# A change to a kernel

A Trainium2 kernel in Tile for eight cores. Each change is traced through the code before it is run; then its result is given, and at the end why.

## The inputs

From the reference program:

~~~python
kernel_name = 'mk_hybrid_d1_jaxref_r4_7e269e'
~~~

The reference program's inputs, by name, type and shape, before any split over the cores:

~~~text
L0_attn_a_x: bfloat16 [2, 2048, 256]
L0_attn_a_W_attn: bfloat16 [256, 768]
L0_attn_a_W_proj: bfloat16 [256, 256]
L0_attn_b_Wq: bfloat16 [256, 256]
L0_attn_b_bq: bfloat16 [256]
L0_attn_b_Wk: bfloat16 [256, 256]
L0_attn_b_bk: bfloat16 [256]
L0_attn_b_Wv: bfloat16 [256, 256]
L0_attn_b_bv: bfloat16 [256]
L0_attn_b_Wo: bfloat16 [256, 256]
L0_attn_b_bo: bfloat16 [256]
L0_attn_b_gamma: bfloat16 [256]
L0_attn_b_beta: bfloat16 [256]
L0_ffn_w1: bfloat16 [1024, 256]
L0_ffn_b1: bfloat16 [1024]
L0_ffn_w2: bfloat16 [256, 1024]
L0_ffn_b2: bfloat16 [256]
~~~

## The kernel

This version passes the check below.

~~~python
import numpy as np
from concourse import bass, mybir
ALU = mybir.AluOpType
ACTF = mybir.ActivationFunctionType
AX = mybir.AxisListType
BF = mybir.dt.bfloat16
F32 = mybir.dt.float32
I32 = mybir.dt.int32
ALL = [list(range(8))]
EPS = 1e-5
SAFE = 1e30
NEG = -1e30
BACKLOG = 1.2
LAG = 1
def input_shard_spec():
    every = ("core_a", "core_b", "hbm")
    group = ("core_b", "hbm")
    return {
        "L0_attn_b_Wq": (None, group),
        "L0_attn_b_Wk": (None, group),
        "L0_attn_b_Wv": (None, group),
        "L0_attn_b_bq": (group,),
        "L0_attn_b_bk": (group,),
        "L0_attn_b_bv": (group,),
        "L0_ffn_w1": (every, None),
        "L0_ffn_w2": (every, None),
    }
def _decay_table():
    nums = np.linspace(0.0, 1.0, 512 - 16 + 1, dtype=np.float32)
    vals = 1.0 - np.power(nums, np.float32(1.0 / np.e))
    vals = np.concatenate([np.ones(15, np.float32), vals]).astype(np.float32)
    dist = np.arange(640)[None, :] - np.arange(128)[:, None]
    return np.where(dist >= 0, vals[np.clip(dist, 0, 511)], 0.0)
def _bf16(a):
    import ml_dtypes
    return np.ascontiguousarray(a.astype(ml_dtypes.bfloat16))
class Layer:
    pass
def kernel(tc, ins, outs):
    nc = tc.nc
    out = outs[0]
    x = ins["L0_attn_a_x"]
    key = np.arange(128)[:, None]
    qry = np.arange(128)[None, :]
    d_decay = nc.inline_tensor(_bf16(_decay_table()), name="c_decay")
    consts = np.concatenate(
        [
            np.eye(128),
            (qry >= key).astype(np.float32),
            ((qry - key) % 32 == 0) / 1024.0,
            np.where(qry >= key, 0.0, NEG),
            np.where(key >= qry, 0.0, NEG),
        ],
        axis=1,
    )
    d_consts = nc.inline_tensor(_bf16(consts), name="c_masks")
    pads = np.isin(np.arange(128) % 32, (16, 17)).astype(np.float32)[:, None]
    d_padk = nc.inline_tensor(pads, name="c_padk")
    with (
        tc.sbuf_pool(name="const", bufs=1) as cp,
        tc.sbuf_pool(name="big", bufs=1) as bp,
        tc.sbuf_pool(name="work", bufs=3) as wp,
        tc.sbuf_pool(name="probs", bufs=6) as pp,
        tc.psum_pool(name="ps_s", bufs=3) as ps_s,
        tc.psum_pool(name="ps_acc", bufs=1) as ps_acc,
        tc.psum_pool(name="ps_m", bufs=1) as ps_m,
    ):
        free_s = [True]
        mbank = ps_m.tile([128, 2, 256], F32, name="mbank")
        turn = [0]
        def mtile(shape, dt, name):
            if free_s[0]:
                return ps_s.tile(shape, dt, name=name, tag="s")
            turn[0] ^= 1
            a = mbank[0 : shape[0], turn[0], :]
            if dt is BF:
                a = a.bitcast(BF)
            a = a[:, 0 : int(np.prod(shape[1:]))]
            if len(shape) == 2:
                return a
            names = "abc"[: len(shape) - 1]
            return a.rearrange(
                f"p ({' '.join(names)}) -> p {' '.join(names)}",
                **{k: v for k, v in zip(names, shape[1:])},
            )
        pid = nc.sync.partition_id()
        x_own = cp.tile([128, 4, 256], BF, name="x_own")
        xsrc = [
            x[b].rearrange("(j c t) d -> c t j d", j=4, c=8)[bass.ds(pid, 1)].rearrange(
                "o t j d -> (o t) j d"
            )
            for b in range(2)
        ]
        for b in range(2):
            nc.sync.dma_start(
                out=x_own[64 * b : 64 * b + 64, 0, :], in_=xsrc[b][:, 0, :]
            )
        cst = cp.tile([128, 640], BF, name="cst")
        nc.scalar.dma_start(out=cst[:], in_=d_consts[:, :])
        decay2 = cp.tile([128, 512], BF, name="decay2")
        ident, tri, fold = cst[:, 0:128], cst[:, 128:256], cst[:, 256:384]
        tri2 = tri.rearrange("p (o q) -> p o q", o=1).broadcast_to([128, 2, 128])
        neg_kq, neg_qk = cst[:, 384:512], cst[:, 512:640]
        padk = cp.tile([128, 1], F32, name="padk")
        nc.scalar.dma_start(out=padk[:], in_=d_padk[:, :])
        A, B = Layer(), Layer()
        A.name, B.name = "A", "B"
        grp = pid % 4
        A.wc = cp.tile([128, 2, 3, 64], BF, name="wcA")
        wa = ins["L0_attn_a_W_attn"].rearrange("(a p) (s c) -> p a s c", p=128, s=3)
        for a in range(2):
            nc.sync.dma_start(
                out=A.wc[:, a, :, :], in_=wa[:, a, :, bass.ds(grp * 64, 64)]
            )
        for b in range(2):
            nc.sync.dma_start(
                out=x_own[64 * b : 64 * b + 64, 1:4, :], in_=xsrc[b][:, 1:4, :]
            )
        decay = cp.tile([128, 640], BF, name="decay")
        nc.scalar.dma_start(out=decay[:], in_=d_decay[:, :])
        nc.scalar.dma_start(out=decay2[:, 0:384], in_=d_decay[:, 0:384])
        nc.scalar.dma_start(out=decay2[:, 384:512], in_=d_decay[:, 0:128])
        w1s = cp.tile([128, 256], BF, name="w1s")
        nc.sync.dma_start(out=w1s[:], in_=ins["L0_ffn_w1"][:, :])
        w2s = cp.tile([128, 256], BF, name="w2s")
        for q in range(4):
            nc.sync.dma_start(
                out=w2s[32 * q : 32 * q + 32, :],
                in_=ins["L0_ffn_w2"][:, 256 * q : 256 * q + 256],
            )
        mhalf = cp.tile([128, 4], F32, name="mhalf")
        onesden = cp.tile([128, 32], BF, name="onesden")
        ones = cp.tile([128, 128], BF, name="ones")
        chk = cp.tile([128, 8], F32, name="chk")
        brow = cp.tile([128, 1536], BF, name="brow")
        yt = cp.tile([128, 16, 32], BF, name="yt")
        for L in (A, B):
            L.wqk = cp.tile([128, 2, 2, 4, 32], BF, name="wqk" + L.name)
            L.bias = cp.tile([128, 2], F32, name="bias" + L.name)
            L.qT = bp.tile([128, 2048], BF, name="qT" + L.name)
            L.kT = bp.tile([128, 2048], BF, name="kT" + L.name)
            L.v = bp.tile([128, 16, 4, 32], BF, name="v" + L.name)
            L.wo = cp.tile([128, 4, 256], BF, name="wo" + L.name)
        def cleared():
            nc.vector.memset(mhalf[:], -0.5)
            nc.gpsimd.memset(brow[:], 0.0)
            nc.gpsimd.memset(A.wo[:], 0.0)
            nc.gpsimd.memset(B.wo[:], 0.0)
            nc.vector.memset(A.wqk[:], 0.0)
            nc.vector.memset(onesden[:, 0:16], 0.0)
            nc.vector.memset(onesden[:, 16:32], 1.0)
            nc.vector.memset(A.bias[:, 0:1], 0.0)
            nc.vector.memset(A.v[:], 0.0)
            nc.vector.memset(ones[:], 1.0)
            nc.vector.memset(B.wqk[:], 0.0)
            nc.vector.memset(yt[:], 0.0)
        def padded_weights(L):
            for s in range(2):
                nc.vector.tensor_copy(
                    L.wqk[:, :, s, :, 0:16],
                    L.wc[:, :, s, :].rearrange("p a (h i) -> p a h i", h=4),
                )
        def stats_of(xs):
            n = len(xs)
            st = wp.tile([128, 4, 6], F32, name="st", bufs=4)
            mv = wp.tile([128, 4, 2], F32, name="mv", bufs=4)
            for i, v in enumerate(xs):
                nc.vector.bn_stats(st[:, i, :], v)
                nc.vector.bn_aggr(mv[:, i, :], st[:, i, :])
            r = wp.tile([128, 4], F32, name="rstd", bufs=4)
            ve = wp.tile([128, 4], F32, name="vareps", bufs=4)
            nc.vector.tensor_scalar(ve[:, 0:n], mv[:, 0:n, 1], EPS, None, op0=ALU.add)
            nc.gpsimd.tensor_tensor(r[:, 0:n], ve[:, 0:n], mhalf[:, 0:n], op=ALU.pow)
            return mv, r
        def normed(v, mv, r, i, dt=BF):
            z = wp.tile([128, 256], dt, name="z" + ("" if dt is BF else "f"))
            nc.vector.tensor_scalar(
                z[:], v, mv[:, i, 0:1], r[:, i : i + 1], op0=ALU.subtract, op1=ALU.mult
            )
            return z
        def transposed(zs):
            pt = mtile([128, len(zs), 2, 128], BF, "pt")
            for i, z in enumerate(zs):
                for a in range(2):
                    nc.tensor.transpose(pt[:, i, a, :], z[:, a * 128 : a * 128 + 128], ident)
            return pt
        def pause(t):
            if not free_s[0]:
                yield t
        def packed(zs, pt, evac=None):
            zv = zs.rearrange("p (b g) a t -> p b g a t", b=2)
            for b in range(2):
                src = pt[:, :, 64 * b : 64 * b + 64]
                if evac == "act" or b == 1 and evac == "both":
                    nc.scalar.copy(zv[:, b, 0], src)
                else:
                    nc.vector.tensor_copy(zv[:, b, 0], src)
            for b in range(2):
                (nc.gpsimd if evac == "act" else nc.vector).tensor_copy(
                    zv[:, b, 1:4].rearrange("p g a t -> p g (a t)"),
                    zv[:, b, 0:1]
                    .rearrange("p g a t -> p g (a t)")
                    .broadcast_to([128, 3, 128]),
                )
        def send_z(xs, tag):
            n = len(xs)
            mv, r = stats_of(xs)
            zs = bp.tile([128, n, 8, 2, 64], BF, name="zs" + tag, tag=f"zs{n}{tag[0]}")
            zr = bp.tile([128, n, 2, 8, 64], BF, name="zr" + tag, tag=f"zr{n}{tag[0]}")
            yield 0.45 * n + 0.9
            z = [normed(v, mv, r, i) for i, v in enumerate(xs)]
            yield 0.35 * n + 0.2
            for i in range(n):
                yield (
                    lambda: transposed([z[i]]),
                    lambda pt: packed(zs[:, i], pt[:, 0]),
                )
            with tc.collective(replica_groups=ALL, shared_outs=[zr[:]], sems=1) as cc:
                inc = 0
                for i in range(n):
                    inc += cc.remote_dma_broadcast_einops(
                        zr[:, i],
                        zs[:, i],
                        remote_sem=cc.sems[0],
                        rearrange="R p S a t -> S p a R t",
                    )
                cc.wait_inc(cc.sems[0], inc, acquire=[zr[:]])
            return zr
        def qkv(L, zr, i, j, first=False):
            w = 512 if first else 256
            def product(s, o, ps=None):
                if ps is None:
                    ps = mtile([128, w], F32, "psqk")
                for a in range(2):
                    nc.tensor.matmul(
                        ps,
                        lhsT=L.wqk[:, a, s].rearrange("p h i -> p (h i)"),
                        rhs=zr[:, i, a, o // 64 : (o + w) // 64],
                        start=a == 0,
                        stop=a == 1,
                    )
                return ps
            def biased(s, o, ps):
                d = (L.qT, L.kT)[s][:, j * 512 + o : j * 512 + o + w]
                if s == 0 and (first or L is A and j < 3):
                    nc.scalar.activation(
                        d, ps[:], ACTF.Identity, bias=L.bias[:, s : s + 1], scale=1.0
                    )
                else:
                    nc.vector.tensor_scalar(d, ps[:], L.bias[:, s : s + 1], None, op0=ALU.add)
            def values():
                pv = mtile([128, 4, 64], F32, "psv")
                for t in range(4):
                    for a in range(2):
                        nc.tensor.matmul(
                            pv[:, t, :],
                            lhsT=zr[:, i, a, 2 * t : 2 * t + 2, :].rearrange("p r t -> p (r t)"),
                            rhs=L.wc[:, a, 2, :],
                            start=a == 0,
                            stop=a == 1,
                        )
                return pv
            def kept(pv):
                o = L.v[:, 4 * j : 4 * j + 4, :, 0:16]
                src = pv[:].rearrange("p t (h i) -> p t h i", h=4)
                if L is A:
                    nc.vector.tensor_copy(o, src)
                else:
                    nc.vector.tensor_tensor(
                        o,
                        src,
                        bv_bc[:]
                        .rearrange("p (o h i) -> p o h i", o=1, h=4)
                        .broadcast_to([128, 4, 4, 16]),
                        op=ALU.add,
                    )
            for o in range(0, 512, w):
                for s in (1, 0) if first else (0, 1):
                    yield lambda ps=None: product(s, o, ps), lambda ps: biased(s, o, ps)
            yield values, kept
        def finish(acc, y, chk):
            T = wp.tile([128, 16, 32], F32, name="T", bufs=2)
            nc.vector.transpose(T[:].rearrange("p c i -> p (c i)"), acc)
            rec = wp.tile([128, 16], F32, name="rec")
            nc.vector.reciprocal(rec[:], T[:, :, 16])
            nc.vector.tensor_tensor(
                yt[:, :, 0:16],
                T[:, :, 0:16],
                rec[:].rearrange("p (c o) -> p c o", o=1).broadcast_to([128, 16, 16]),
                op=ALU.mult,
            )
            nc.vector.transpose(y[:], yt[:].rearrange("p c i -> p (c i)"))
            both = wp.tile([128, 16], F32, name="both")
            nc.vector.scalar_tensor_tensor(
                both[:], T[:, :, 16], 1.0, rec[:], op0=ALU.mult, op1=ALU.add, accum_out=chk
            )
        class Chunk:
            def __init__(self, L, qc, chk):
                self.L, self.qc, self.chk = L, qc, chk
                self.y = bp.tile([128, 512], BF, name=f"y{L.name}{qc}")
                d = 4 * qc
                tiles = [[k] for k in range(d)] + [[d], [d + 1, d + 3], [d + 2]]
                heavy = [t for t in tiles if t[0] >= d - 4 * (L is A)]
                light = [t for t in tiles if t not in heavy]
                order = sorted(
                    [((i + 0.5) / len(light), t) for i, t in enumerate(light)]
                    + [((i + 1.0) / len(heavy), t) for i, t in enumerate(heavy)]
                )
                self.units = [Unit(self, t) for _, t in order]
                self.units[0].first = self.units[-1].last = True
                assert self.units[0].segs[0].off == 0
        class Seg:
            pass
        class Unit:
            def __init__(self, c, kts):
                self.c, self.segs, self.w = c, [], 0
                self.first = self.last = False
                q0 = 4 * c.qc
                for kt in kts:
                    g = Seg()
                    g.kt, g.pos = kt, self.w
                    g.off = max(0, kt - q0) * 128
                    g.w = 512 - g.off
                    g.diag = kt >= q0
                    g.band, g.o = 0, 0
                    if c.L is A and kt >= q0 - 4:
                        g.o = 0 if g.diag else (q0 - kt) * 128
                        g.band = g.w if g.diag else min(512, 640 - g.o)
                    self.w += g.w
                    self.segs.append(g)
                self.diag = self.segs[0].diag
                self.band = sum(g.band for g in self.segs)
                self.S, self.P, self.PD = [None, None], [None, None], [None, None]
            def scores(self):
                L, c = self.c.L, self.c
                for p in range(2):
                    self.S[p] = ps_s.tile([128, 2, 512], F32, name="S", tag="s")
                for g in self.segs:
                    for h in range(4):
                        nc.tensor.matmul(
                            self.S[h // 2][:, h % 2, g.pos : g.pos + g.w],
                            lhsT=L.kT[32 * h : 32 * h + 32, g.kt * 128 : g.kt * 128 + 128],
                            rhs=L.qT[32 * h : 32 * h + 32, c.qc * 512 + g.off : c.qc * 512 + 512],
                            start=True,
                            stop=not (g.diag and L is A),
                        )
                    if g.diag and L is A:
                        for h in range(4):
                            nc.tensor.matmul(
                                self.S[h // 2][:, h % 2, g.pos : g.pos + 128],
                                lhsT=ident,
                                rhs=neg_kq,
                                start=False,
                                stop=True,
                            )
            def exp(self, p):
                w, n = self.w, self.band
                now[0] += 0.07 + w * 2 * 0.82e-3
                P = self.P[p] = pp.tile([128, 2, 512], BF, name="P")
                nc.scalar.activation(P[:, :, 0:w], self.S[p][:, :, 0:w], ACTF.Exp, scale=0.25)
                if self.diag and self.c.L is B:
                    busy(0.07 + 0.14 * len(self.segs))
                    for g in self.segs:
                        m = P[:, :, g.pos : g.pos + 128]
                        nc.vector.tensor_tensor(m, m, tri2, op=ALU.mult)
                if n:
                    busy(0.05 + n * 2 * 0.55e-3)
                    PD = self.PD[p] = pp.tile([128, 2, 512], BF, name="PD")
                    t = decay2 if len(self.segs) == 2 else decay[:, self.segs[0].o :]
                    nc.vector.tensor_tensor(
                        PD[:, :, 0:n],
                        P[:, :, 0:n],
                        t[:, 0:n].rearrange("p (o q) -> p o q", o=1).broadcast_to([128, 2, n]),
                        op=ALU.mult,
                    )
            def weigh(self):
                L, c = self.c.L, self.c
                if self.first:
                    c.acc = ps_acc.tile([128, 512], F32, name="acc", tag="acc")
                for g in self.segs:
                    last = self.last and g is self.segs[-1]
                    for h in range(4):
                        nc.tensor.matmul(
                            c.acc[32 * h : 32 * h + 32, g.off : 512],
                            lhsT=onesden[:] if L is A else L.v[:, g.kt, h, :],
                            rhs=self.P[h // 2][:, h % 2, g.pos : g.pos + g.w],
                            start=self.first,
                            stop=last and not g.band,
                            skip_group_check=True,
                        )
                    if g.band:
                        for h in range(4):
                            nc.tensor.matmul(
                                c.acc[32 * h : 32 * h + 32, g.off : g.off + g.band],
                                lhsT=L.v[:, g.kt, h, :],
                                rhs=self.PD[h // 2][:, h % 2, g.pos : g.pos + g.band],
                                start=False,
                                stop=last,
                                skip_group_check=True,
                            )
                if self.last:
                    busy(2.1)
                    finish(c.acc[:], c.y, c.chk)
        def shift_by_max(L, qc):
            for t in range(4):
                q0 = qc * 512 + t * 128
                M = wp.tile([128, 4, 32], BF, name="M", bufs=1)
                nc.vector.memset(M[:], 0.0)
                for h in range(4):
                    nb = q0 // 512 + 1
                    mx = wp.tile([128, 4], F32, name="mx", bufs=1)
                    for kb in range(nb):
                        w = min(512, q0 + 128 - kb * 512)
                        S = mtile([128, 512], F32, "Sm")
                        nc.tensor.matmul(
                            S[:, 0:w],
                            lhsT=L.qT[32 * h : 32 * h + 32, q0 : q0 + 128],
                            rhs=L.kT[32 * h : 32 * h + 32, kb * 512 : kb * 512 + w],
                            start=True,
                            stop=True,
                        )
                        T = wp.tile([128, 512], F32, name="Tm", bufs=1)
                        if kb == nb - 1:
                            if w > 128:
                                nc.vector.tensor_copy(T[:, 0 : w - 128], S[:, 0 : w - 128])
                            nc.vector.tensor_tensor(
                                T[:, w - 128 : w], S[:, w - 128 : w], neg_qk, op=ALU.add
                            )
                        else:
                            nc.vector.tensor_copy(T[:, 0:w], S[:, 0:w])
                        nc.vector.tensor_reduce(
                            mx[:, kb : kb + 1], T[:, 0:w], axis=AX.X, op=ALU.max
                        )
                    m = wp.tile([128, 1], F32, name="m1", bufs=1)
                    nc.vector.tensor_reduce(
                        m[:], mx[:, 0:nb], axis=AX.X, op=ALU.max, negate=True
                    )
                    nc.vector.tensor_copy(M[:, h, 16:17], m[:])
                    nc.vector.tensor_tensor(
                        M[:, h, 17:18], m[:], M[:, h, 16:17], op=ALU.subtract
                    )
                ps = mtile([128, 128], F32, "psM")
                nc.tensor.matmul(
                    ps[:],
                    lhsT=M[:].rearrange("p h i -> p (h i)"),
                    rhs=ident,
                    start=True,
                    stop=True,
                )
                nc.vector.tensor_tensor(
                    L.qT[:, q0 : q0 + 128], L.qT[:, q0 : q0 + 128], ps[:], op=ALU.add
                )
        def redo(c):
            L = c.L
            shift_by_max(L, c.qc)
            acc = wp.tile([128, 512], F32, name="acc_redo", bufs=1)
            nc.vector.memset(acc[:], 0.0)
            for u in [g for u in c.units for g in u.segs]:
                w, kt = u.w, u.kt
                P = wp.tile([128, 4, 512], BF, name="P_redo", bufs=1)
                for h in range(4):
                    S = mtile([128, 512], F32, "S_redo")
                    nc.tensor.matmul(
                        S[:, 0:w],
                        lhsT=L.kT[32 * h : 32 * h + 32, kt * 128 : kt * 128 + 128],
                        rhs=L.qT[32 * h : 32 * h + 32, c.qc * 512 + u.off : c.qc * 512 + 512],
                        start=True,
                        stop=not u.diag,
                    )
                    if u.diag:
                        nc.tensor.matmul(
                            S[:, 0:128], lhsT=ident, rhs=neg_kq, start=False, stop=True
                        )
                    nc.scalar.activation(P[:, h, 0:w], S[:, 0:w], ACTF.Exp, scale=0.25)
                pv = mtile([128, 512], F32, "pv_redo")
                for h in range(4):
                    nc.tensor.matmul(
                        pv[32 * h : 32 * h + 32, 0:w],
                        lhsT=onesden[:] if L is A else L.v[:, kt, h, :],
                        rhs=P[:, h, 0:w],
                        start=True,
                        stop=not u.band,
                        skip_group_check=True,
                    )
                if u.band:
                    n = u.band
                    PD = wp.tile([128, 4, 512], BF, name="PD_redo", bufs=1)
                    nc.vector.tensor_tensor(
                        PD[:, :, 0:n],
                        P[:, :, 0:n],
                        decay[:, u.o : u.o + n]
                        .rearrange("p (o q) -> p o q", o=1)
                        .broadcast_to([128, 4, n]),
                        op=ALU.mult,
                    )
                    for h in range(4):
                        nc.tensor.matmul(
                            pv[32 * h : 32 * h + 32, 0:n],
                            lhsT=L.v[:, kt, h, :],
                            rhs=PD[:, h, 0:n],
                            start=False,
                            stop=True,
                            skip_group_check=True,
                        )
                nc.vector.tensor_tensor(
                    acc[:, u.off : 512], acc[:, u.off : 512], pv[:, 0:w], op=ALU.add
                )
            c2 = wp.tile([128, 1], F32, name="c2", bufs=1)
            finish(acc[:], c.y, c2[:])
        def send_y(chunks, tag):
            n = len(chunks)
            yr = bp.tile([128, 8, n, 64], BF, name="yr" + tag, tag=f"yr{n}")
            with tc.collective(replica_groups=ALL, shared_outs=[yr[:]], sems=1) as cc:
                inc = 0
                for i, c in enumerate(chunks):
                    inc += cc.remote_dma_broadcast_einops(
                        yr[:, :, i],
                        c.y[:].rearrange("p (s t) -> p s t", s=8),
                        remote_sem=cc.sems[0],
                        rearrange="R p S t -> S p R t",
                    )
                cc.wait_inc(cc.sems[0], inc, acquire=[yr[:]])
            return yr
        def project(L, yr, i):
            ps = mtile([128, 256], F32, "pspr")
            for b in range(2):
                o = ps[64 * b : 64 * b + 64, :]
                if L is B:
                    nc.tensor.matmul(
                        o,
                        lhsT=ones[:, 0:64],
                        rhs=brow[:, 1280:1536],
                        start=True,
                        stop=False,
                        skip_group_check=True,
                    )
                for g in range(4):
                    nc.tensor.matmul(
                        o,
                        lhsT=yr[:, 4 * b + g, i, :],
                        rhs=L.wo[:, g, :],
                        start=g == 0 and L is A,
                        stop=g == 3,
                        skip_group_check=True,
                    )
            return ps
        def hidden(z_t, R0, n, bias):
            ph = mtile([128, n, 128], F32, "ph")
            for q in range(n):
                R = R0 + q
                if bias:
                    nc.tensor.matmul(
                        ph[:, q, :],
                        lhsT=brow[:, R * 128 : R * 128 + 128],
                        rhs=ones[:],
                        start=True,
                        stop=False,
                    )
                for a in range(2):
                    nc.tensor.matmul(
                        ph[:, q, :],
                        lhsT=wT[:, R, a * 128 : a * 128 + 128],
                        rhs=z_t[:, a, :],
                        start=a == 0 and not bias,
                        stop=a == 1,
                    )
            return ph
        def front(L, chunks, hp, tag, last=False):
            n = len(chunks)
            yield from pause(1.8)
            yr = send_y(chunks, L.name + tag)
            yield from pause(2.2 + 0.4 * n)
            for i, c in enumerate(chunks):
                c.xa = bp.tile([128, 256], F32, name=f"xa_{c.qc}", tag=f"xa_{c.qc}")
                if L is A:
                    yield (
                        lambda: project(L, yr, i),
                        lambda ps: nc.vector.tensor_tensor(
                            c.xa[:], x_own[:, c.qc, :], ps[:], op=ALU.add
                        ),
                    )
                    continue
                if last:
                    t = project(L, yr, i)
                else:
                    t = wp.tile([128, 256], F32, name="yo")
                    yield (
                        lambda: project(L, yr, i),
                        lambda ps: nc.vector.tensor_copy(t[:], ps[:]),
                    )
                mv, r = stats_of([t[:]])
                yield 1.4
                u = wp.tile([128, 256], F32, name="yn")
                nc.vector.scalar_tensor_tensor(
                    u[:], t[:], mv[:, 0, 0:1], gam[:], op0=ALU.subtract, op1=ALU.mult
                )
                nc.vector.scalar_tensor_tensor(
                    c.xa[:], u[:], r[:, 0:1], c.of_a.x2b[:], op0=ALU.mult, op1=ALU.add
                )
            mv, r = stats_of([c.xa[:] for c in chunks])
            yield 0.45 * n + 0.9
            z = [normed(c.xa[:], mv, r, i) for i, c in enumerate(chunks)]
            yield 0.35 * n + 0.2
            zt = wp.tile([128, 2, 2, 128], BF, name="zt", bufs=2)
            yield (
                lambda: transposed(z),
                lambda pt: nc.vector.tensor_copy(zt[:, 0:n], pt[:]),
            )
            yield 0.5
            while not have_w:
                yield 0.5
            if last:
                for R in (0, 4):
                    ph = hidden(zt[:, 0], R, 4, True)
                    nc.scalar.activation(hp[:, 0, R : R + 4, :], ph[:], ACTF.Gelu)
                return
            for i in range(n):
                for R in range(0, 8, 2):
                    yield (
                        lambda: hidden(zt[:, i], R, 2, False),
                        lambda ph: nc.vector.tensor_tensor(
                            hp[:, i, R : R + 2, :],
                            ph[:],
                            b1T[:, R : R + 2]
                            .rearrange("p (r o) -> p r o", o=1)
                            .broadcast_to([128, 2, 128]),
                            op=ALU.add,
                        ),
                    )
        def gelu(hp, n, tag):
            yield from pause(0.5)
            hT = bp.tile([128, n, 8, 128], BF, name="hT" + tag, tag=f"hT{n}")
            nc.scalar.activation(
                hT[:].rearrange("p n r t -> p (n r t)"),
                hp.rearrange("p n r t -> p (n r t)"),
                ACTF.Gelu,
            )
            now[0] += 2.56 + 0.85 * n
            return hT
        def back(chunks, outs_, hT):
            def product(i):
                po = mtile([128, 256], F32, "po")
                nc.tensor.matmul(
                    po[:], lhsT=ones[:], rhs=brow[:, 1024:1280], start=True, stop=False
                )
                for R in range(8):
                    nc.tensor.matmul(
                        po[:],
                        lhsT=hT[:, i, R, :],
                        rhs=wT[:, :, 256 + 32 * R : 256 + 32 * R + 32],
                        start=False,
                        stop=R == 7,
                    )
                return po
            for i, c in enumerate(chunks):
                yield (
                    lambda: product(i),
                    lambda po: nc.vector.tensor_tensor(outs_[i], c.xa[:], po[:], op=ALU.add),
                )
        def hidden_rows(n, tag):
            return bp.tile([128, n, 8, 128], BF, name="hp" + tag, tag=f"hp{n}")
        def end_a(chunks, hp, tag, last=False):
            for c in chunks:
                c.x2 = bp.tile([128, 256], F32, name=f"x2_{c.qc}", tag=f"x2_{c.qc}")
                c.x2b = bp.tile([128, 256], F32, name=f"x2b_{c.qc}", tag=f"x2b_{c.qc}")
            hT = hp if last else (yield from gelu(hp, len(chunks), "A" + tag))
            yield from back(chunks, [c.x2[:] for c in chunks], hT)
            zr = yield from send_z([c.x2[:] for c in chunks], "B" + tag)
            for c in chunks:
                nc.gpsimd.tensor_tensor(c.x2b[:], c.x2[:], bet[:], op=ALU.add)
            yield from pause(1.7 + 0.75 * len(chunks))
            while not have_b:
                yield 0.5
            for i, c in enumerate(chunks):
                yield from qkv(B, zr, i, c.qc)
                ready.add(c.qc)
        def end_b(chunks, hp, tag, flags=False, last=False):
            n = len(chunks)
            w = 258 if flags else 256
            x4 = bp.tile([128, n, w], BF, name="x4" + tag, tag=f"x4{n}")
            og = bp.tile([128, 8, n, w], BF, name="og" + tag, tag=f"og{n}")
            if flags:
                ok = wp.tile([128, 8], BF, name="ok", bufs=1)
                nc.vector.tensor_scalar(ok[:], chk[:], SAFE, None, op0=ALU.is_lt)
                with nc.allow_low_precision("counts up to eight"):
                    nc.vector.tensor_reduce(
                        x4[:, 0, 256:257], ok[:], axis=AX.X, op=ALU.add
                    )
                nc.vector.memset(x4[:, 0, 257:258], 0.0)
            hT = hp if last else (yield from gelu(hp, n, "B" + tag))
            yield from back(chunks, [x4[:, i, 0:256] for i in range(n)], hT)
            yield from pause(0.5)
            with tc.collective(replica_groups=ALL, shared_outs=[og[:]], sems=1) as cc:
                inc = 0
                for i in range(n):
                    inc += cc.remote_dma_broadcast_einops(
                        og[:, :, i], x4[:, i, :], remote_sem=cc.sems[0], repeat="R p f -> S p R f"
                    )
                cc.wait_inc(cc.sems[0], inc, acquire=[og[:]])
            for i, c in enumerate(chunks):
                j = c.qc
                for b in range(2):
                    eng = nc.scalar if free_s[0] and b == 1 else nc.sync
                    eng.dma_start(
                        out=out[b, j * 512 : j * 512 + 512, :].rearrange(
                            "(r t) d -> t r d", r=8
                        ),
                        in_=og[64 * b : 64 * b + 64, :, i, 0:256],
                    )
            return og
        def signs(w, tag):
            lt = wp.tile([128, 256], BF, name="lt" + tag, bufs=1)
            nc.vector.tensor_scalar(lt[:], w[:], 0.0, None, op0=ALU.is_lt)
            sg = wp.tile([128, 256], BF, name="sg" + tag, bufs=1)
            nc.vector.scalar_tensor_tensor(
                sg[:], w[:], 0.0, lt[:], op0=ALU.is_gt, op1=ALU.subtract
            )
            return sg
        def abs_sum(w, tag):
            al = wp.tile([128, 1], F32, name="al" + tag, bufs=1)
            nc.vector.tensor_reduce(
                al[:], w[:], axis=AX.X, op=ALU.add, apply_absolute_value=True
            )
            return al
        def run(gen):
            while True:
                try:
                    got = next(gen)
                    if isinstance(got, tuple):
                        got[1](got[0]())
                except StopIteration as e:
                    return e.value
        ENG = {
            mybir.EngineType.PE,
            mybir.EngineType.Activation,
            mybir.EngineType.DVE,
        }
        zrA = [
            bp.tile([128, 1, 2, 8, 64], BF, name=f"zrA{j}", tag=f"zrA{j}") for j in range(4)
        ]
        def early(j, mv, r, i, evac):
            z = normed(x_own[:, j, :], mv, r, i)
            pt = transposed([z])
            zs = bp.tile([128, 1, 8, 2, 64], BF, name=f"zsA{j}", tag=f"zsA{j}")
            packed(zs[:, 0], pt[:, 0], evac)
            return zs
        def sent(cc, sem, j, zs):
            return cc.remote_dma_broadcast_einops(
                zrA[j][:, 0], zs[:, 0], remote_sem=sem, rearrange="R p S a t -> S p a R t"
            )
        with tc.manual_schedule(engines=ENG | {mybir.EngineType.Pool}):
            cleared()
            with tc.collective(
                replica_groups=ALL, shared_outs=[zrA[0][:], zrA[1][:]], sems=2
            ) as cc:
                mv0, r0 = stats_of([x_own[:, 0, :]])
                nc.vector.tensor_copy(A.bias[:, 1:2], padk[:])
                padded_weights(A)
                zs0 = early(0, mv0, r0, 0, "both")
                inc0 = sent(cc, cc.sems[0], 0, zs0)
                mv1, r1 = stats_of([x_own[:, 1, :]])
                cc.wait_inc(cc.sems[0], inc0, acquire=[zrA[0][:]])
                zs1 = early(1, mv1, r1, 0, "both")
                inc1 = sent(cc, cc.sems[1], 1, zs1)
                first = qkv(A, zrA[0], 0, 0, first=True)
                for _ in range(2):
                    fill, empty = next(first)
                    empty(fill())
                mv2, r2 = stats_of([x_own[:, j, :] for j in (2, 3)])
                nc.gpsimd.memset(B.v[:], 1.0)
                cc.wait_inc(cc.sems[1], inc1, acquire=[zrA[1][:]])
        for n, o, c in (
            ("L0_ffn_b1", 0, 1024),
            ("L0_ffn_b2", 1024, 256),
            ("L0_attn_b_bo", 1280, 256),
        ):
            nc.sync.dma_start(
                out=brow[0:1, o : o + c], in_=ins[n].rearrange("(o c) -> o c", o=1)
            )
        for L, n in ((A, "L0_attn_a_W_proj"), (B, "L0_attn_b_Wo")):
            w = ins[n].rearrange("(g h i) d -> h i g d", g=4, h=4)
            for h in range(4):
                nc.sync.dma_start(out=L.wo[32 * h : 32 * h + 16, :, :], in_=w[h])
        B.wc = cp.tile([128, 2, 3, 64], BF, name="wcB")
        for s, n in enumerate(("q", "k", "v")):
            nc.sync.dma_start(
                out=B.wc[:, :, s, :],
                in_=ins["L0_attn_b_W" + n].rearrange("(a p) c -> p a c", p=128),
            )
        b_small = cp.tile([128, 2], BF, name="b_small")
        for s, n in enumerate(("q", "k")):
            bv = ins["L0_attn_b_b" + n].rearrange("(h i o) -> h i o", h=4, o=1)
            for h in range(4):
                nc.sync.dma_start(
                    out=b_small[32 * h : 32 * h + 16, s : s + 1], in_=bv[h]
                )
        bv_bc = cp.tile([128, 64], BF, name="bv_bc")
        gam = cp.tile([128, 256], BF, name="gam")
        bet = cp.tile([128, 256], BF, name="bet")
        for t, n, c in ((bv_bc, "bv", 64), (gam, "gamma", 256), (bet, "beta", 256)):
            nc.sync.dma_start(
                out=t[:],
                in_=ins["L0_attn_b_" + n].rearrange("(o c) -> o c", o=1).broadcast_to([128, c]),
            )
        wT = cp.tile([128, 8, 512], BF, name="wT")
        b1T = cp.tile([128, 8], F32, name="b1T")
        def ffn_weights():
            wsend = cp.tile([128, 512], BF, name="wsend")
            al2 = abs_sum(w2s, "2")
            parts = wp.tile([128, 4], BF, name="parts", bufs=1)
            rest = wp.tile([128, 2], F32, name="rest", bufs=1)
            nc.vector.tensor_copy(parts[:, 0:1], al2[:])
            nc.vector.tensor_tensor(rest[:, 0:1], al2[:], parts[:, 0:1], op=ALU.subtract)
            nc.vector.tensor_copy(parts[:, 1:2], rest[:, 0:1])
            nc.vector.tensor_tensor(
                rest[:, 1:2], rest[:, 0:1], parts[:, 1:2], op=ALU.subtract
            )
            nc.vector.tensor_copy(parts[:, 2:3], rest[:, 1:2])
            yield 1.0
            alpha2 = wp.tile([128, 1], F32, name="alpha2", bufs=1)
            def folded():
                ps = mtile([128, 4], F32, "ps_al")
                for k in range(3):
                    nc.tensor.matmul(
                        ps[:, 0:1],
                        lhsT=fold,
                        rhs=parts[:, k : k + 1],
                        start=k == 0,
                        stop=k == 2,
                    )
                return ps
            yield folded, lambda ps: nc.vector.tensor_copy(alpha2[:], ps[:, 0:1])
            al1 = abs_sum(w1s, "1")
            nc.vector.tensor_scalar(al1[:], al1[:], 1.0 / 256, None, op0=ALU.mult)
            s1 = signs(w1s, "1")
            nc.vector.tensor_scalar(s1[:], s1[:], al1[:, 0:1], None, op0=ALU.mult)
            yield 1.0
            yield (
                lambda: transposed([s1]),
                lambda p1: nc.vector.tensor_copy(
                    wsend[:, 0:256].rearrange("p (a c) -> p a c", a=2), p1[:, 0]
                ),
            )
            s2 = signs(w2s, "2")
            nc.vector.tensor_scalar(s2[:], s2[:], alpha2[:, 0:1], None, op0=ALU.mult)
            yield 1.0
            yield (
                lambda: transposed([s2]),
                lambda p2: nc.vector.tensor_copy(
                    wsend[:, 256:512].rearrange("p (q a d) -> p a q d", q=4, a=2),
                    p2[:, 0].rearrange("p a (q d) -> p a q d", q=4),
                ),
            )
            def biases():
                ps = mtile([128, 8], F32, "psb1")
                for R in range(8):
                    nc.tensor.matmul(
                        ps[:, R : R + 1],
                        lhsT=brow[:, R * 128 : R * 128 + 128],
                        rhs=ones[:, 0:1],
                        start=True,
                        stop=True,
                    )
                return ps
            yield biases, lambda ps: nc.vector.tensor_copy(b1T[:], ps[:])
            with tc.collective(replica_groups=ALL, shared_outs=[wT[:]], sems=1) as cc:
                inc = cc.remote_dma_broadcast_einops(
                    wT[:], wsend[:], remote_sem=cc.sems[0], repeat="R p f -> S p R f"
                )
                cc.wait_inc(cc.sems[0], inc, acquire=[wT[:]])
            yield from pause(3.0)
            have_w.append(True)
        def prepare_b():
            padded_weights(B)
            yield 0.75
            bz = cp.tile([128, 2], F32, name="bz")
            nc.vector.memset(bz[:], 0.0)
            for h in range(4):
                nc.vector.tensor_copy(
                    bz[32 * h : 32 * h + 16, :], b_small[32 * h : 32 * h + 16, :]
                )
            nc.vector.tensor_copy(B.bias[:, 0:1], bz[:, 0:1])
            nc.vector.tensor_add(B.bias[:, 1:2], bz[:, 1:2], padk[:])
            have_b.append(True)
        ready_a, ready, have_w, have_b = {0, 1}, set(), [], []
        now = [0.0]
        vector = [0.0]
        def busy(t):
            vector[0] = max(vector[0], now[0]) + t
        def start_a():
            while hooks:
                yield 0.1
            yield from second
            yield from qkv(A, zrA[2], 0, 2)
            ready_a.add(2)
            yield from ffn_weights()
            yield from qkv(A, zrA[3], 0, 3)
            ready_a.add(3)
            yield from prepare_b()
        ca = [Chunk(A, j, chk[:, j : j + 1]) for j in range(4)]
        cb = [Chunk(B, j, chk[:, 4 + j : 5 + j]) for j in range(4)]
        for i, c in enumerate(cb):
            c.of_a = ca[i]
        hps = {}
        def after(c):
            L, i = c.L, c.qc
            if L is A:
                if i == 0:
                    return
                cs = ca[0:2] if i == 1 else [c]
                tag = "PPQY"[i]
                hp = hidden_rows(len(cs), "A" + tag)
                yield from front(A, cs, hp[:], tag)
                yield from end_a(cs, hp[:], tag)
            elif i == 1:
                hps[B] = hidden_rows(3, "BX")
                yield from front(B, cb[0:2], hps[B][:, 0:2], "P")
                have_p.add(B)
            elif i == 2:
                yield from front(B, cb[2:3], hps[B][:, 2:3], "Q")
                while B not in have_p:
                    yield 0.5
                yield from end_b(cb[0:3], hps[B][:], "X")
            elif i == 3:
                hp = hidden_rows(1, "BY")
                yield from front(B, cb[3:4], hp[:], "Y", last=True)
                og_last.append((yield from end_b(cb[3:4], hp[:], "Y", flags=True, last=True)))
        have_p = set()
        og_last = []
        stream = [u for c in ca + cb for u in c.units]
        side, due = [[], [start_a()]], [0.0, 0.0]
        held, full = [None, None], []
        def start(k, gen):
            if not side[k]:
                due[k] = now[0]
            side[k].append(gen)
        def step(lanes=(0, 1)):
            if vector[0] > now[0] + BACKLOG:
                return
            if full:
                k, empty, ps = full.pop()
                empty(ps)
                busy(0.45)
            for k in lanes:
                while side[k] and due[k] <= now[0] and not (full and full[0][0] == k):
                    if held[k] is None:
                        try:
                            got = next(side[k][0])
                        except StopIteration:
                            side[k].pop(0)
                            continue
                        if not isinstance(got, tuple):
                            due[k] = now[0] + got
                            continue
                        held[k] = got
                    if full:
                        break
                    fill, empty = held[k]
                    held[k] = None
                    full.append((k, empty, fill()))
        def force(lanes):
            now[0] = max(now[0], vector[0] - BACKLOG)
            if not full:
                now[0] = max(now[0], min(due[k] for k in lanes if side[k]))
            step(lanes)
        def need(u):
            have = ready_a if u.c.L is A else ready
            while u.c.qc not in have:
                force([1] if u.c.L is A or u.c.qc == 2 else [0])
        with tc.manual_schedule(engines=ENG):
            n = len(stream)
            stream[0].scores()
            free_s[0] = False
            run(first)
            z23 = [normed(x_own[:, j, :], mv2, r2, j - 2) for j in (2, 3)]
            second = qkv(A, zrA[1], 0, 1, first=True)
            both = ps_s.tile([128, 2, 512], F32, name="psqk1", tag="s")
            def chunk_one():
                fill, empty = next(second)
                empty(fill(both[:, turn2.pop(), :]))
            turn2 = [1, 0]
            def chunks_two_three():
                zss = []
                for j in (2, 3):
                    pt = transposed([z23[j - 2]])
                    zss.append(
                        bp.tile([128, 1, 8, 2, 64], BF, name=f"zsA{j}", tag=f"zsA{j}")
                    )
                    packed(zss[-1][:, 0], pt[:, 0], "act")
                with tc.collective(
                    replica_groups=ALL,
                    shared_outs=[zrA[2][:], zrA[3][:]],
                    sems=1,
                    stream="chunks 2 and 3",
                ) as cc:
                    inc = sum(sent(cc, cc.sems[0], j, zss[j - 2]) for j in (2, 3))
                    cc.wait_inc(cc.sems[0], inc, acquire=[zrA[2][:], zrA[3][:]])
            hooks = {(0, 0): chunk_one, (0, 1): chunk_one, (1, 1): chunks_two_three}
            done = 0
            def weigh(k):
                u = stream[k]
                u.weigh()
                if u.last and k < n - 1:
                    start(1 if u.c in (ca[2], cb[1]) else 0, after(u.c))
            for k, u in enumerate(stream):
                u.exp(0)
                hooks.pop((k, 0), lambda: None)()
                if k + 1 < n:
                    need(stream[k + 1])
                    stream[k + 1].scores()
                step()
                u.exp(1)
                hooks.pop((k, 1), lambda: None)()
                while done <= k - LAG - stream[done].first:
                    weigh(done)
                    done += 1
                step()
            while done < n:
                weigh(done)
                done += 1
            while full or any(side):
                force((0, 1))
            free_s[0] = True
            run(after(cb[3]))
        ps = mtile([1, 8], F32, "pschk")
        nc.tensor.matmul(
            ps[:], lhsT=ones[:, 0:1], rhs=og_last[0][:, :, 0, 256], start=True, stop=True
        )
        cnt = wp.tile([1, 1], I32, name="cnt", bufs=1)
        nc.vector.tensor_reduce(cnt[:], ps[:], axis=AX.X, op=ALU.min)
        v = nc.values_load(
            cnt[0:1, 0:1],
            engines=(
                mybir.EngineType.PE,
                mybir.EngineType.Activation,
                mybir.EngineType.DVE,
                mybir.EngineType.Pool,
                mybir.EngineType.SP,
            ),
            min_val=0,
            max_val=1024,
        )
        with tc.If(v < 1024):
            for L, cs in ((A, ca), (B, cb)):
                for c in cs:
                    redo(c)
                    hp = hidden_rows(1, L.name + "R")
                    run(front(L, [c], hp[:], "R", last=True))
                    if L is A:
                        run(end_a([c], hp[:], "R", last=True))
                    else:
                        run(end_b([c], hp[:], "R", last=True))
~~~

## The check

Each version is built for the chip and then run in the instruction-level simulator with its race detector on. The run must end, and the outputs must be finite and agree with the reference within bounds. A version can fail by a data race, a semaphore race, a deadlock, NaN or inf, wrong values, a read of memory that it has not written, or a refusal by the build. The simulator fills memory that was never written with NaN and refuses most reads of bytes that still belong to an earlier tile. Tile gives a tile its slot at its first write; tiles of one tag take their slots in the order in which the code first writes them, while other ready work may be reordered; a deadlock over slots is found when the kernel is built.

## Change 1, to the kernel above

~~~diff
--- before.py
+++ after.py
@@ -276,7 +276,10 @@
                     )
             for o in range(0, 512, w):
                 for s in (1, 0) if first else (0, 1):
-                    yield lambda ps=None: product(s, o, ps), lambda ps: biased(s, o, ps)
+                    yield (
+                        lambda ps=None, s=s, o=o: product(s, o, ps),
+                        lambda ps, s=s, o=o: biased(s, o, ps),
+                    )
             yield values, kept
         def finish(acc, y, chk):
             T = wp.tile([128, 16, 32], F32, name="T", bufs=2)
@@ -891,6 +894,7 @@
             while hooks:
                 yield 0.1
             yield from second
+            yield 3.0
             yield from qkv(A, zrA[2], 0, 2)
             ready_a.add(2)
             yield from ffn_weights()
@@ -976,17 +980,23 @@
             second = qkv(A, zrA[1], 0, 1, first=True)
             both = ps_s.tile([128, 2, 512], F32, name="psqk1", tag="s")
             def chunk_one():
-                fill, empty = next(second)
-                empty(fill(both[:, turn2.pop(), :]))
-            turn2 = [1, 0]
+                for p in (1, 0):
+                    products.append((next(second), both[:, p, :]))
+                    products[-1][0][0](both[:, p, :])
+                (_, keep), ps = products.pop(0)
+                keep(ps)
+            def chunk_one_queries():
+                (_, keep), ps = products.pop()
+                keep(ps)
+            products, pts, zss = [], [], []
+            def turned():
+                pts.extend(transposed([z]) for z in z23)
             def chunks_two_three():
-                zss = []
                 for j in (2, 3):
-                    pt = transposed([z23[j - 2]])
                     zss.append(
                         bp.tile([128, 1, 8, 2, 64], BF, name=f"zsA{j}", tag=f"zsA{j}")
                     )
-                    packed(zss[-1][:, 0], pt[:, 0], "act")
+                    packed(zss[-1][:, 0], pts[j - 2][:, 0], "act")
                 with tc.collective(
                     replica_groups=ALL,
                     shared_outs=[zrA[2][:], zrA[3][:]],
@@ -995,7 +1005,12 @@
                 ) as cc:
                     inc = sum(sent(cc, cc.sems[0], j, zss[j - 2]) for j in (2, 3))
                     cc.wait_inc(cc.sems[0], inc, acquire=[zrA[2][:], zrA[3][:]])
-            hooks = {(0, 0): chunk_one, (0, 1): chunk_one, (1, 1): chunks_two_three}
+            hooks = {
+                (0, 0): chunk_one,
+                (0, 1): chunk_one_queries,
+                (1, 0): turned,
+                (1, 1): chunks_two_three,
+            }
             done = 0
             def weigh(k):
                 u = stream[k]
~~~

### Trace

1. Hunks in order.
 - `qkv`: the yielded lambdas take `s=s, o=o` as defaults.
 - `start_a`: a `yield 3.0` after `yield from second`; it touches only the host-side clock `due[1]`.
 - `chunk_one`: takes two products at once, into `both[:, 1, :]` then `both[:, 0, :]` (tag "s", PSUM), and evacuates the first. `chunk_one_queries` evacuates the second.
 - `turned`: two transposes into `mbank` halves, kept in `pts`. `chunks_two_three` now only packs from `pts`; `zss` moves outward.
 - `hooks`: four entries, (0,0), (0,1), (1,0), (1,1).

2. Binding. Does drawing two items from `second` before using either give a lambda the wrong `s`? With `first=True`, `w=512`, the loop is o=0 with s in (1, 0). Item one carries s=1, o=0 and item two s=0, o=0, fixed by the defaults. Without the defaults the K evacuation, which runs after the second `next`, would see s=0; the first hunk closes that. Call forms: `fill(both[:, p, :])` fills `ps`, `fill()` in `step` leaves None, and `empty(ps)` passes one argument. `products[-1][0][0]` is the fill; `(_, keep), ps = products.pop(0)` unpacks ((fill, keep), view). All match. The third item of `second`, `values, kept`, stays for `start_a`.

3. Banks of `both`. The tile is [128,2,512] F32, 4096 bytes per partition, two banks. K occupies bank index 1, Q index 0. PE writes Q while VectorE may read K: different banks, so the PSUM page's collision rule for one bank and quadrant is not met. Each group is start at a=0, stop at a=1, alone in its bank, so its `first_mm` clears no other open group. PSUM total: 3 slots × 2 banks + acc + mbank = 8, unchanged.

4. Slots of tag "s". First writes in code order: S0p0, S0p1 (`stream[0].scores()`), `both` at (0,0), then S1p0 and S1p1. Three slots: S0p0, S0p1, `both`. S1p0 needs exp(0) of unit 0, already issued. S1p1 needs S0p1's slot, freed by `u.exp(1)`, or `both`, freed by the K evacuation at (0,0) and the Q evacuation at (0,1). Does PE wait in a ring? PE order: K, Q, scores(1). ACT order: exp(0,p0), exp(0,p1), Q evacuation (s==0 and first goes to `nc.scalar.activation`), exp(1,p0). exp(0,p1) depends only on scores(0), so S1p1 obtains a slot; the Q evacuation depends on the Q product, issued on PE before scores(1). At k=1, S2p0 and S2p1 need two of `both`, S1p0; `both` is freed by the K evacuation on VectorE and the Q evacuation, S1p0 by exp(1,p0), the last two on ACT ahead of exp(1,p1), and none of the three waits for scores(2). No ring is formed.

5. VectorE in that stretch: `kept` of `first`, the two `normed` for `z23`, PD of exp(0,p0), then K evacuation, then PD of exp(0,p1). The K evacuation waits for PE's K product, which waits for `zrA[1]`; its arrival is awaited by `cc.wait_inc(cc.sems[1], inc1, acquire=[zrA[1][:]])` in the earlier block. Neither PE product waits on this VectorE point.

6. Consumers of chunk 1 q and k. Chunk 0 has tiles [0], [1,3], [2], so stream[0..2]; `stream[3].scores()` is emitted at k=2. K is written at (0,0), Q at (0,1), both in `L.kT`/`L.qT` columns 512 to 1023, before that. For v of chunk 1, `start_a` runs `second`'s values once `hooks` is empty. Each hook is popped before its call, all four keys are visited by k=1, and the step ending k=1 has now about 0.8 past the last `due`, so values are filled there and kept at the next step. The first weigh of chunk 1 requires `3 <= k - 1 - 1`, so k=5. The write precedes the read in program order.

7. `turned`. Is a half of `mbank` overwritten while pending? `run(first)` flips `turn` from 0 to 1 for values; the transposes take 0 then 1. Each pt is 256 bf16, 512 bytes in a 1024-byte half, so the two do not overlap. Half 1 was read by `kept` on VectorE, a tracked dependence on the same tile. Between (1,0) and (1,1): `need(stream[2])` passes since chunk 0 is in `ready_a`; `scores` uses "s"; `step` only reaches `while hooks: yield 0.1` because (1,1) is still in the dict; side[0] is empty, since no weigh has run (0 <= 1-1-1 is false). So no `mtile` intervenes, and both pts survive to `packed`.

8. Accumulate bits: the PSUM page states that a narrow transpose clears the bank's bits but overwrites only its own elements. The other half holds finished data, not an open group, so nothing is lost. Pairs are aligned words: unit step, run length 128, even start.

9. `packed(..., "act")`: ScalarE reads PSUM, GpSimd copies only SBUF `zv`. Engines are legal. ACT copies follow exp(1,p1) and depend on PE transposes issued before scores(2); scores(2) waits on exps and the K and Q evacuations earlier than these copies. Next, values in `mbank` flip to half 0 after the ACT reads, tracked on the tile. `z` tiles: two live of three bufs, released earlier than before.

10. `yield 3.0`. Could a lane starve? `need` for chunk 2 calls `force([1])` only while the chunk is not in `ready_a`, and that advances `now[0]` to `due[1]` when nothing is full, so the delay cannot block it. Chunk 3's need drives lane 1 through `ffn_weights` to `ready_a.add(3)`, so `have_w` is set before any B need. `have_b` follows in `prepare_b` after one 0.75 delay during the 15 units of ca[3], ahead of `force([0])` for cb[0]. `after(ca[2])` is queued behind `start_a`, whose remainder is short by then; its single-buffer tags `hp1`, `yr1` have nearly all of ca[3] to finish before `after(ca[3])` begins. The 3.0 is absorbed at the chunk-3 forcing; exact later emission times cannot be totalled by hand.

11. Weighing. No access is found without a writer, an order or a slot. The riskiest new access is holding two transposes in `mbank` across a `step`; `while hooks: yield 0.1` closes it, along with the two-half `turn`. The late-binding danger is closed by the defaults. The remaining doubt is the shifted lane timing over single-buffer tags. The forecast is a pass.

Verdict before the run: it passes the check (chance of passing: 88 in 100).

### Result

The version passed the check.

## Why change 1 passed

A near version read memory that it had not written, or went out of bounds:

~~~text
concourse.bass_interp.WorkerFailure: Worker process crashed during simulation: 2 (exit code 1), 3 (exit code 1), 5 (exit code 1), 6 (exit code 1), 7 (exit code 1)
Worker 2 raised RuntimeError: Attempt to read data for sbuf tensor kTA_151 (id: 23) accessed memory that's uninitialized
(The other workers' errors are in this exception's `raised`, and on stderr.)
~~~

From that version to this one:

~~~diff
--- before.py
+++ after.py
@@ -277,5 +277,8 @@
             for o in range(0, 512, w):
                 for s in (1, 0) if first else (0, 1):
-                    yield lambda ps=None: product(s, o, ps), lambda ps: biased(s, o, ps)
+                    yield (
+                        lambda ps=None, s=s, o=o: product(s, o, ps),
+                        lambda ps, s=s, o=o: biased(s, o, ps),
+                    )
             yield values, kept
         def finish(acc, y, chk):
~~~

The change draws two items from `second` before evacuating either. `chunk_one` calls `next(second)` twice, filling each product at once, and only then runs `keep(ps)` for the first; `chunk_one_queries` runs the other later. With `first=True` the order is s=1 (keys), then s=0 (queries).

A plain Python lambda looks `s` up when called. After the second `next`, the generator's `s` is 0, so the keys' `keep` would run `biased` with s=0. The fills are safe, since each runs before the next item is drawn.

The line that keeps it right is `lambda ps, s=s, o=o: biased(s, o, ps)`, which fixes s=1 at the yield.

The near version lacks only these defaults. There both evacuations write `L.qT` columns 512 to 1023 and nothing writes the same columns of `L.kT`. The scores of chunk 1 read them as `lhsT=L.kT[...]`, and the message names `kTA_151` as uninitialized. The rule comes from Python's closure semantics in the code; the check supplies the refusal of unwritten memory. The kernel before the change was protected because its `chunk_one` evacuated each item before drawing the next.

On a chip. No chip run of this version is shown, and a pass in the simulator leaves that open.

The trace in hindsight. The forecast was right. Step 2 decided it: it found the keys' evacuation running after the second `next` and the defaults that close it; the near run confirms this.

Step 5 is loose where it says that the arrival of `zrA[1]` "is awaited by" the call: `cc.wait_inc` only declares that the count will come, and it is this core's later reads of `zrA[1]`, the buffer in `acquire=`, that wait for it.

Step 7 holds at "Each pt is 256 bf16, 512 bytes in a 1024-byte half, so the two do not overlap": 256 × 2 = 512 and 256 × 4 = 1024.

Step 10 holds at "`force([0])` for cb[0]": `need` uses lane 1 only for A or `qc == 2`, and `ready` for cb[0] comes from `after(ca[1])`, started on lane 0.

Step 10's "The 3.0 is absorbed at the chunk-3 forcing" was not computed; the pass shows only that the shifted timing did no harm in the simulator, not where the delay is absorbed.

To carry over. When a change draws several items from a generator before calling the lambdas they carry, check that each lambda binds the loop variables at its yield.
